# First version of the full DLRM tower in raw Bass: embedding gathers, transposes, per-sample Gram products, a DRAM relayout and a three-layer MLP, on five hand-synchronised engine programs

A Trainium2 kernel in raw Bass, reviewed for correctness before it was run.

## The reference

~~~python
import numpy as np
import jax
import jax.numpy as jnp
def _softmax(x, axis=-1):
    return jax.nn.softmax(x, axis=axis)
def _gelu(x):
    return jax.nn.gelu(x, approximate=True)
def _silu(x):
    return jax.nn.silu(x)
def _sigmoid(x):
    return jax.nn.sigmoid(x)
def _layernorm(x, axis=-1, eps=1e-05):
    m = jnp.mean(x, axis=axis, keepdims=True)
    v = jnp.var(x, axis=axis, keepdims=True)
    return (x - m) / jnp.sqrt(v + eps)
def _scatter_add(tgt, idx, src, axis=0):
    return tgt.at[idx].add(src)
def _segment_sum(src, seg, n):
    return jax.ops.segment_sum(src, seg, n)
kernel_name = 'mk_dlrm_tower_d1_rec_r8_bba43b'
def setup_inputs(seed: int=0):
    np.random.seed(seed)
    _w = jnp.asarray
    def _rec_inputs():
        import jax
        import jax.numpy as jnp
        _tk = jax.random.key(seed)
        ids = jnp.stack([jax.random.randint(jax.random.fold_in(_tk, 200 + f), (2048,), 0, v, jnp.int32) for f, v in enumerate([1250, 12500, 125000, 1250, 1000, 1000, 1250, 1250, 1250, 1250, 1000, 1000, 1250, 12500, 1250, 1000, 1000, 1000, 1000, 1250, 1000, 1000, 1250, 1250, 12500, 12500])], axis=1)
        tbl_0 = 0.05 * jax.random.normal(jax.random.fold_in(_tk, 500 + 0), (1250, 128), jnp.float32)
        tbl_1 = 0.05 * jax.random.normal(jax.random.fold_in(_tk, 500 + 1), (12500, 128), jnp.float32)
        tbl_2 = 0.05 * jax.random.normal(jax.random.fold_in(_tk, 500 + 2), (125000, 128), jnp.float32)
        tbl_3 = 0.05 * jax.random.normal(jax.random.fold_in(_tk, 500 + 3), (1250, 128), jnp.float32)
        tbl_4 = 0.05 * jax.random.normal(jax.random.fold_in(_tk, 500 + 4), (1000, 128), jnp.float32)
        tbl_5 = 0.05 * jax.random.normal(jax.random.fold_in(_tk, 500 + 5), (1000, 128), jnp.float32)
        tbl_6 = 0.05 * jax.random.normal(jax.random.fold_in(_tk, 500 + 6), (1250, 128), jnp.float32)
        tbl_7 = 0.05 * jax.random.normal(jax.random.fold_in(_tk, 500 + 7), (1250, 128), jnp.float32)
        tbl_8 = 0.05 * jax.random.normal(jax.random.fold_in(_tk, 500 + 8), (1250, 128), jnp.float32)
        tbl_9 = 0.05 * jax.random.normal(jax.random.fold_in(_tk, 500 + 9), (1250, 128), jnp.float32)
        tbl_10 = 0.05 * jax.random.normal(jax.random.fold_in(_tk, 500 + 10), (1000, 128), jnp.float32)
        tbl_11 = 0.05 * jax.random.normal(jax.random.fold_in(_tk, 500 + 11), (1000, 128), jnp.float32)
        tbl_12 = 0.05 * jax.random.normal(jax.random.fold_in(_tk, 500 + 12), (1250, 128), jnp.float32)
        tbl_13 = 0.05 * jax.random.normal(jax.random.fold_in(_tk, 500 + 13), (12500, 128), jnp.float32)
        tbl_14 = 0.05 * jax.random.normal(jax.random.fold_in(_tk, 500 + 14), (1250, 128), jnp.float32)
        tbl_15 = 0.05 * jax.random.normal(jax.random.fold_in(_tk, 500 + 15), (1000, 128), jnp.float32)
        tbl_16 = 0.05 * jax.random.normal(jax.random.fold_in(_tk, 500 + 16), (1000, 128), jnp.float32)
        tbl_17 = 0.05 * jax.random.normal(jax.random.fold_in(_tk, 500 + 17), (1000, 128), jnp.float32)
        tbl_18 = 0.05 * jax.random.normal(jax.random.fold_in(_tk, 500 + 18), (1000, 128), jnp.float32)
        tbl_19 = 0.05 * jax.random.normal(jax.random.fold_in(_tk, 500 + 19), (1250, 128), jnp.float32)
        tbl_20 = 0.05 * jax.random.normal(jax.random.fold_in(_tk, 500 + 20), (1000, 128), jnp.float32)
        tbl_21 = 0.05 * jax.random.normal(jax.random.fold_in(_tk, 500 + 21), (1000, 128), jnp.float32)
        tbl_22 = 0.05 * jax.random.normal(jax.random.fold_in(_tk, 500 + 22), (1250, 128), jnp.float32)
        tbl_23 = 0.05 * jax.random.normal(jax.random.fold_in(_tk, 500 + 23), (1250, 128), jnp.float32)
        tbl_24 = 0.05 * jax.random.normal(jax.random.fold_in(_tk, 500 + 24), (12500, 128), jnp.float32)
        tbl_25 = 0.05 * jax.random.normal(jax.random.fold_in(_tk, 500 + 25), (12500, 128), jnp.float32)
        _rk = jax.random.fold_in(_tk, 7)
        r_dense_features = -0.000520686 + 1.00062 * jax.random.normal(jax.random.fold_in(_rk, 101), (2048, 128), jnp.float32)
        W_top1 = 0.0405887 * jax.random.normal(jax.random.fold_in(_tk, 801), (607, 512), jnp.float32)
        W_top2 = 0.0441942 * jax.random.normal(jax.random.fold_in(_tk, 802), (512, 256), jnp.float32)
        W_top3 = 0.0625 * jax.random.normal(jax.random.fold_in(_tk, 803), (256, 1), jnp.float32)
        b_top1 = jnp.zeros((512,), jnp.float32)
        b_top2 = jnp.zeros((256,), jnp.float32)
        return (r_dense_features, ids, tbl_0, tbl_1, tbl_2, tbl_3, tbl_4, tbl_5, tbl_6, tbl_7, tbl_8, tbl_9, tbl_10, tbl_11, tbl_12, tbl_13, tbl_14, tbl_15, tbl_16, tbl_17, tbl_18, tbl_19, tbl_20, tbl_21, tbl_22, tbl_23, tbl_24, tbl_25, W_top1, b_top1, W_top2, b_top2, W_top3)
    r_dense_features, ids, tbl_0, tbl_1, tbl_2, tbl_3, tbl_4, tbl_5, tbl_6, tbl_7, tbl_8, tbl_9, tbl_10, tbl_11, tbl_12, tbl_13, tbl_14, tbl_15, tbl_16, tbl_17, tbl_18, tbl_19, tbl_20, tbl_21, tbl_22, tbl_23, tbl_24, tbl_25, W_top1, b_top1, W_top2, b_top2, W_top3 = _rec_inputs()
    def _L0_rec_setup():
        import jax, jax.numpy as jnp
        import numpy as np
        NUM_SPARSE = 26
        EMBED_DIM = 128
        BATCH = 2048
        key = jax.random.key(seed)
        k1, k2 = jax.random.split(key)
        dense_features = jax.random.normal(k1, (BATCH, EMBED_DIM), dtype=jnp.float32)
        sparse_features = jax.random.normal(k2, (BATCH, NUM_SPARSE, EMBED_DIM), dtype=jnp.float32)
        return {'dense_features': dense_features, 'sparse_features': sparse_features}
    _L0_rec_all = _L0_rec_setup()
    _L0_rec_in = {k: v for k, v in _L0_rec_all.items() if k in ()}
    del _L0_rec_all
    return {'r_dense_features': r_dense_features, 'ids': ids, 'tbl_0': tbl_0, 'tbl_1': tbl_1, 'tbl_2': tbl_2, 'tbl_3': tbl_3, 'tbl_4': tbl_4, 'tbl_5': tbl_5, 'tbl_6': tbl_6, 'tbl_7': tbl_7, 'tbl_8': tbl_8, 'tbl_9': tbl_9, 'tbl_10': tbl_10, 'tbl_11': tbl_11, 'tbl_12': tbl_12, 'tbl_13': tbl_13, 'tbl_14': tbl_14, 'tbl_15': tbl_15, 'tbl_16': tbl_16, 'tbl_17': tbl_17, 'tbl_18': tbl_18, 'tbl_19': tbl_19, 'tbl_20': tbl_20, 'tbl_21': tbl_21, 'tbl_22': tbl_22, 'tbl_23': tbl_23, 'tbl_24': tbl_24, 'tbl_25': tbl_25, 'W_top1': W_top1, 'b_top1': b_top1, 'W_top2': W_top2, 'b_top2': b_top2, 'W_top3': W_top3}
def reference(r_dense_features, ids, tbl_0, tbl_1, tbl_2, tbl_3, tbl_4, tbl_5, tbl_6, tbl_7, tbl_8, tbl_9, tbl_10, tbl_11, tbl_12, tbl_13, tbl_14, tbl_15, tbl_16, tbl_17, tbl_18, tbl_19, tbl_20, tbl_21, tbl_22, tbl_23, tbl_24, tbl_25, W_top1, b_top1, W_top2, b_top2, W_top3):
    import jax
    import jax.numpy as jnp
    def _L0_rec_ref(dense_features, sparse_features):
        import jax, jax.numpy as jnp
        import numpy as np
        NUM_SPARSE = 26
        EMBED_DIM = 128
        BATCH = 2048
        F = NUM_SPARSE + 1
        combined = jnp.concatenate([dense_features[:, None, :], sparse_features], axis=1)
        interactions = jnp.einsum('bfd,bgd->bfg', combined, combined)
        iu, ju = jnp.triu_indices(F, k=1)
        interactions_flat = interactions[:, iu, ju]
        return jnp.concatenate([dense_features, interactions_flat], axis=1)
    e = jnp.stack([tbl_0[ids[:, 0]], tbl_1[ids[:, 1]], tbl_2[ids[:, 2]], tbl_3[ids[:, 3]], tbl_4[ids[:, 4]], tbl_5[ids[:, 5]], tbl_6[ids[:, 6]], tbl_7[ids[:, 7]], tbl_8[ids[:, 8]], tbl_9[ids[:, 9]], tbl_10[ids[:, 10]], tbl_11[ids[:, 11]], tbl_12[ids[:, 12]], tbl_13[ids[:, 13]], tbl_14[ids[:, 14]], tbl_15[ids[:, 15]], tbl_16[ids[:, 16]], tbl_17[ids[:, 17]], tbl_18[ids[:, 18]], tbl_19[ids[:, 19]], tbl_20[ids[:, 20]], tbl_21[ids[:, 21]], tbl_22[ids[:, 22]], tbl_23[ids[:, 23]], tbl_24[ids[:, 24]], tbl_25[ids[:, 25]]], axis=1)
    z = _L0_rec_ref(r_dense_features, e)
    z = z.reshape(z.shape[0], -1)
    h = jnp.concatenate([z, r_dense_features], axis=1)
    h = jnp.maximum(h @ W_top1 + b_top1, 0.0)
    h = jnp.maximum(h @ W_top2 + b_top2, 0.0)
    y = h @ W_top3
    return y
_drawn_inputs = setup_inputs
def setup_inputs(seed=0):
    import zlib
    import numpy as np
    out = dict(_drawn_inputs(seed))
    spreads = {'b_top1': (0.0, 0.1), 'b_top2': (0.0, 0.1)}
    factors = {}
    for name, (base, spread) in spreads.items():
        noise = np.random.default_rng([zlib.crc32(name.encode()), seed]).standard_normal(out[name].shape)
        drawn = base * np.exp(spread * noise) if base else spread * noise
        out[name] = jnp.asarray(drawn.astype(out[name].dtype))
    for name, factor in factors.items():
        out[name] = (out[name] * factor).astype(out[name].dtype)
    return out
~~~

## The kernel

A first version; none has passed the check yet.

The kernel computes the whole tower in fp32, four 128-sample tiles per turn and two tiles per MLP pass. GpSimd gathers embedding rows, TensorE transposes them to put the feature dimension on partitions, and one 27x27 Gram product per sample lands in a column tile of PSUM. The upper triangle goes through a DRAM scratch so that pairs become partitions for the first layer, and the two dense weight blocks are summed once because both multiply the same features. Every engine runs its own loop against monotone semaphores, so gathers, Gram work and the MLP of neighbouring turns overlap.

~~~python
from contextlib import ExitStack
import concourse.bass as bass
from concourse import mybir
P = 128
F32 = mybir.dt.float32
U32 = mybir.dt.uint32
ALU = mybir.AluOpType
ACT = mybir.ActivationFunctionType
QUAD = 32
NJ = P // QUAD
PAIR = 2
SLOTS = 2 * PAIR
GROUP = 4
DMA = 16
def build_dlrm(nc, dense, ids, tables, w1, b1, w2, b2, w3, out):
    B, D = dense.shape
    NT = len(tables)
    F = NT + 1
    N1, N2 = w1.shape[1], w2.shape[1]
    C1, C2 = N1 // P, N2 // P
    NPAIR = F * (F - 1) // 2
    TURNS = B // (P * SLOTS)
    COLS = PAIR * P
    QT = QUAD * PAIR
    HALF = QUAD // 2
    GROUPS = -(-F // GROUP)
    assert D == P and B == TURNS * P * SLOTS and (GROUPS * SLOTS) % 2 == 0
    chunks, rows, at = [[0, 0]], [], 0
    for f in range(F - 1):
        n = F - 1 - f
        if chunks[-1][1] + n > P:
            chunks.append([at, 0])
        rows.append((f, n, len(chunks) - 1, chunks[-1][1]))
        chunks[-1][1] += n
        at += n
    ZC = len(chunks)
    assert at == NPAIR
    with ExitStack() as ctx:
        def sb(name, shape, dt=F32):
            return ctx.enter_context(nc.sbuf_tensor(name, shape, dt))
        def ps(name, shape):
            return ctx.enter_context(nc.psum_tensor(name, shape, F32))
        def sem(name):
            return ctx.enter_context(nc.semaphore(name))
        idx = sb("idx", [P, SLOTS, NT], U32)
        rows_sb = sb("rows_sb", [P, SLOTS, F, D])
        xt = sb("xt", [P, SLOTS, P, F])
        gram_sb = sb("gram_sb", [P, 2, F, QT])
        z_sb = sb("z_sb", [P, 2, ZC, COLS])
        w1z = sb("w1z", [P, ZC, N1])
        w1d = sb("w1d", [P, 2, N1])
        w1s = sb("w1s", [P, N1])
        w2_sb = sb("w2_sb", [P, C1, N2])
        w3_sb = sb("w3_sb", [P, C2])
        b1_sb = sb("b1_sb", [P, C1])
        b2_sb = sb("b2_sb", [P, C2])
        h1 = sb("h1", [P, C1, COLS])
        h2 = sb("h2", [P, C2, COLS])
        y_sb = sb("y_sb", [1, 2, COLS])
        ones = sb("ones", [P, P])
        ident = sb("ident", [P, P])
        turn_ps = ps("turn_ps", [P, 2, 512])
        gram_ps = ps("gram_ps", [P, 2, 512])
        mlp_ps = ps("mlp_ps", [P, 2, 512])
        y_ps = ps("y_ps", [P, 512])
        weights_in = sem("weights_in")
        w1s_ready = sem("w1s_ready")
        ones_ready = sem("ones_ready")
        ident_ready = sem("ident_ready")
        gram_cleared = sem("gram_cleared")
        idx_in = [sem(f"idx_in{s}") for s in range(SLOTS)]
        dense_in = [sem(f"dense_in{s}") for s in range(SLOTS)]
        gathered = [sem(f"gathered{s}") for s in range(SLOTS)]
        turned = sem("turned")
        xt_by = [sem("xt_by_act"), sem("xt_by_dve")]
        gram_ready = sem("gram_ready")
        gram_copied = sem("gram_copied")
        z_out = [sem("z_out0"), sem("z_out1")]
        z_in = [sem("z_in0"), sem("z_in1")]
        mlp_ready = sem("mlp_ready")
        mlp_copied = sem("mlp_copied")
        y_ready = sem("y_ready")
        y_copied = sem("y_copied")
        y_out = [sem("y_out0"), sem("y_out1")]
        z_dram = nc.dram_tensor("z_dram", (2, F, F, NJ, QT), F32, kind="Internal").ap()
        out_v = out.rearrange("(i a j q) o -> i j a (q o)", a=PAIR, j=NJ, q=QUAD)
        xt_pair = xt[:, :, :, :].rearrange("d (h a) (j q) f -> d h f j a q", a=PAIR, j=NJ)
        w1s_c = w1s[:, :].rearrange("d (p c) -> d c p", c=C1)
        w1z_c = w1z[:, :, :].rearrange("d k (p c) -> d k c p", c=C1)
        w2_c = w2_sb[:, :, :].rearrange("d k (p c) -> d k c p", c=C2)
        NW = ZC + 6
        block = ctx.enter_context(nc.Block())
        def group_index(s, g):
            return GROUPS * s + g
        def before(bank, k, S):
            return S * (GROUPS * SLOTS // 2) + (k + 1 - bank) // 2
        @block.sync
        def _(sp):
            def load_tile(S, s, first):
                t = S * SLOTS + s
                if not first:
                    sp.wait_ge(gathered[s], S * (DMA * NT))
                sp.dma_start(idx[:, s, :], ids[bass.ds(t * P, P), :].bitcast(U32)).then_inc(idx_in[s], DMA)
                if not first:
                    sp.wait_ge(turned, (S - 1) * (GROUPS * SLOTS) + GROUPS * (s + 1))
                sp.dma_start(rows_sb[:, s, 0, :], dense[bass.ds(t * P, P), :]).then_inc(dense_in[s], DMA)
            def move_z(S, h, first):
                sp.wait_ge(gram_copied, S * (2 * SLOTS) + 2 * PAIR * (h + 1))
                if not first:
                    sp.wait_ge(z_in[h], S * (DMA * len(rows)))
                for j in range(NJ):
                    sp.dma_start(z_dram[h, :, :, j, :], gram_sb[j * QUAD:j * QUAD + F, h, :, :]).then_inc(z_out[h], DMA)
                sp.wait_ge(z_out[h], (S + 1) * (DMA * NJ))
                if not first:
                    sp.wait_ge(mlp_ready, (2 * S + h - 2) * (C1 + C2) + C1)
                for f, n, c, p0 in rows:
                    sp.dma_start(z_sb[p0:p0 + n, h, c, :],
                                 z_dram[h, f, f + 1:F, :, :].rearrange("g j q -> g (j q)")).then_inc(z_in[h], DMA)
            def store_y(S, h):
                sp.wait_ge(y_copied, 2 * S + h + 1)
                sp.dma_start(out_v[bass.ds(2 * S + h, 1)],
                             y_sb[0:1, h, :].rearrange("o (j a q) -> o j a q", j=NJ, a=PAIR)).then_inc(y_out[h], DMA)
            for s in range(SLOTS):
                load_tile(0, s, True)
            for a, b in ((w1d[:, 0, :], w1[0:D, :]), (w1d[:, 1, :], w1[D + NPAIR:2 * D + NPAIR, :]),
                         (w2_sb[:, :, :], w2.rearrange("(p c) n -> p c n", c=C1)),
                         (w3_sb[:, :], w3.rearrange("(p c) o -> p (c o)", c=C2)),
                         (b1_sb[:, :], b1.rearrange("(p c) -> p c", c=C1)),
                         (b2_sb[:, :], b2.rearrange("(p c) -> p c", c=C2))):
                sp.dma_start(a, b).then_inc(weights_in, DMA)
            for c, (r0, n) in enumerate(chunks):
                sp.dma_start(w1z[0:n, c, :], w1[D + r0:D + r0 + n, :]).then_inc(weights_in, DMA)
            def pair(S, h, first, last):
                if not last:
                    for a in range(PAIR):
                        load_tile(S + 1, h * PAIR + a, False)
                move_z(S, h, first)
            pair(0, 0, True, False)
            pair(0, 1, True, False)
            store_y(0, 0)
            with sp.Fori(1, TURNS - 1) as S:
                pair(S, 0, False, False)
                store_y(S - 1, 1)
                pair(S, 1, False, False)
                store_y(S, 0)
            pair(TURNS - 1, 0, False, True)
            store_y(TURNS - 2, 1)
            pair(TURNS - 1, 1, False, True)
            store_y(TURNS - 1, 0)
            store_y(TURNS - 1, 1)
            for h in range(2):
                sp.wait_ge(y_out[h], TURNS * DMA)
        @block.gpsimd
        def _(gp):
            gp.memset(ones[:, :], 1.0).then_inc(ones_ready, 1)
            gp.wait_ge(ones_ready, 1)
            gp.affine_select(ident[:, :], ones[:, :], pattern=[[-1, P]], compare_op=ALU.is_equal, fill=0.0,
                             base=0, channel_multiplier=1).then_inc(ident_ready, 1)
            def gather(S, s, first):
                gp.wait_ge(idx_in[s], (S + 1) * DMA)
                if not first:
                    gp.wait_ge(turned, (S - 1) * (GROUPS * SLOTS) + GROUPS * (s + 1))
                    gp.nop(nofuse=True)
                for f in range(NT):
                    gp.indirect_dma_start(
                        out=rows_sb[:, s, f + 1, :], out_offset=None, in_=tables[f],
                        in_offset=bass.IndirectOffsetOnAxis(ap=idx[:, s, f:f + 1], axis=0)
                    ).then_inc(gathered[s], DMA)
            for s in range(SLOTS):
                gather(0, s, True)
            with gp.Fori(1, TURNS) as S:
                for s in range(SLOTS):
                    gather(S, s, False)
        def copy_turned(eng, copy, bank, S, s):
            for g in range(GROUPS):
                k = group_index(s, g)
                if k % 2 == bank:
                    n = min(GROUP, F - g * GROUP)
                    eng.wait_ge(turned, S * (GROUPS * SLOTS) + k + 1)
                    copy(xt[:, s, :, g * GROUP:g * GROUP + n].rearrange("d p f -> d f p"),
                         turn_ps[:, bank, 0:n * P].rearrange("d (f p) -> d f p", p=P)).then_inc(xt_by[bank], 1)
        @block.scalar
        def _(act):
            def mlp(S, h, first):
                U = C1 + C2
                base = S * (2 * U) + h * U
                for u in range(U):
                    act.wait_ge(mlp_ready, base + u + 1)
                    dst, bias = (h1[:, u, :], b1_sb[:, u:u + 1]) if u < C1 else (h2[:, u - C1, :], b2_sb[:, u - C1:u - C1 + 1])
                    act.activation(dst, mlp_ps[:, u % 2, 0:COLS], ACT.Relu, bias=bias).then_inc(mlp_copied, 1)
                act.wait_ge(y_ready, 2 * S + h + 1)
                if not first:
                    act.wait_ge(y_out[h], S * DMA)
                act.copy(y_sb[0:1, h, :], y_ps[0:1, 0:COLS]).then_inc(y_copied, 1)
            def front(S, h):
                for a in range(PAIR):
                    copy_turned(act, act.copy, 0, S, h * PAIR + a)
            act.wait_ge(weights_in, NW * DMA)
            front(0, 0)
            front(0, 1)
            mlp(0, 0, True)
            front(1, 0)
            mlp(0, 1, True)
            front(1, 1)
            mlp(1, 0, False)
            with act.Fori(2, TURNS) as S:
                front(S, 0)
                mlp(S - 1, 1, False)
                front(S, 1)
                mlp(S, 0, False)
            mlp(TURNS - 1, 1, False)
        @block.vector
        def _(dve):
            for b in range(2):
                dve.memset(gram_ps[:, b, 0:HALF * F], 0.0).then_inc(gram_cleared, 1)
            def tile(S, s, first):
                h, a = s // PAIR, s % PAIR
                copy_turned(dve, dve.tensor_copy, 1, S, s)
                if a == 0 and not first:
                    dve.wait_ge(z_out[h], S * (DMA * NJ))
                for b in range(2):
                    dve.wait_ge(gram_ready, S * (2 * SLOTS) + 2 * s + b + 1)
                    q0 = a * QUAD + b * HALF
                    dve.tensor_copy(gram_sb[:, h, :, q0:q0 + HALF],
                                    gram_ps[:, b, 0:HALF * F].rearrange("p (q g) -> p g q", g=F)
                                    ).then_inc(gram_copied, 1)
            tile(0, 0, True)
            dve.wait_ge(weights_in, NW * DMA)
            dve.tensor_tensor(w1s[:, :], w1d[:, 0, :], w1d[:, 1, :], ALU.add).then_inc(w1s_ready, 1)
            for s in range(1, SLOTS):
                tile(0, s, True)
            with dve.Fori(1, TURNS) as S:
                for s in range(SLOTS):
                    tile(S, s, False)
        @block.tensor
        def _(pe):
            def turn(S, s, first):
                pe.wait_ge(gathered[s], (S + 1) * (DMA * NT))
                pe.wait_ge(dense_in[s], (S + 1) * DMA)
                for g in range(GROUPS):
                    k = group_index(s, g)
                    bank = k % 2
                    if not (first and k < 2):
                        pe.wait_ge(xt_by[bank], before(bank, k, S))
                    n = min(GROUP, F - g * GROUP)
                    for i in range(n):
                        mm = pe.transpose(turn_ps[:, bank, i * P:(i + 1) * P],
                                          rows_sb[:, s, g * GROUP + i, :], ident[:, :])
                    mm.then_inc(turned, 1)
            def grams(S, s, first):
                for bank in range(2):
                    pe.wait_ge(xt_by[bank], before(bank, group_index(s, GROUPS), S))
                for b in range(2):
                    if not (first and s == 0):
                        pe.wait_ge(gram_copied, S * (2 * SLOTS) + 2 * s + b - 1)
                    for q in range(HALF):
                        for j in range(NJ):
                            p = j * QUAD + b * HALF + q
                            mm = pe.matmul(gram_ps[j * QUAD:j * QUAD + F, b, q * F:(q + 1) * F],
                                           xt[:, s, p, :], xt[:, s, p, :], start=True, stop=True,
                                           tile_position=(0, j * QUAD))
                    mm.then_inc(gram_ready, 1)
            def front(S, h, first):
                for a in range(PAIR):
                    turn(S, h * PAIR + a, first)
                    grams(S, h * PAIR + a, first)
            def mlp(S, h, first):
                U = C1 + C2
                base = S * (2 * U) + h * U
                pe.wait_ge(z_in[h], (S + 1) * (DMA * len(rows)))
                for u in range(U):
                    if not (first and u < 2):
                        pe.wait_ge(mlp_copied, base + u - 1)
                    o = mlp_ps[:, u % 2, 0:COLS]
                    if u < C1:
                        for c, (r0, n) in enumerate(chunks):
                            pe.matmul(o, w1z_c[0:n, c, u, :], z_sb[0:n, h, c, :], start=(c == 0), stop=False)
                        mm = pe.matmul(o, w1s_c[:, u, :], xt_pair[:, h, 0, :, :, :], start=False, stop=True)
                    else:
                        if u == C1:
                            pe.wait_ge(mlp_copied, base + C1)
                        for c in range(C1):
                            mm = pe.matmul(o, w2_c[:, c, u - C1, :], h1[:, c, :], start=(c == 0), stop=(c == C1 - 1))
                    mm.then_inc(mlp_ready, 1)
                pe.wait_ge(mlp_copied, base + U)
                if not first:
                    pe.wait_ge(y_copied, 2 * S + h)
                for c in range(C2):
                    mm = pe.matmul(y_ps[0:1, 0:COLS], w3_sb[:, c:c + 1], h2[:, c, :], start=(c == 0), stop=(c == C2 - 1))
                mm.then_inc(y_ready, 1)
            pe.wait_ge(ident_ready, 1)
            pe.wait_ge(gram_cleared, 2)
            front(0, 0, True)
            front(0, 1, True)
            pe.wait_ge(weights_in, NW * DMA)
            pe.wait_ge(w1s_ready, 1)
            mlp(0, 0, True)
            with pe.Fori(1, TURNS) as S:
                front(S, 0, False)
                mlp(S - 1, 1, False)
                front(S, 1, False)
                mlp(S, 0, False)
            mlp(TURNS - 1, 1, False)
def kernel(**inputs):
    import numpy as np
    import concourse.bacc as bacc
    from concourse.bass_utils import run_bass_kernel_spmd as run
    nc = bacc.Bacc("TRN2", target_bir_lowering=False, num_devices=1)
    arrays, aps = {}, {}
    for name, a in inputs.items():
        a = np.ascontiguousarray(a)
        arrays["in_" + name] = a
        aps[name] = nc.dram_tensor("in_" + name, a.shape, mybir.dt.from_np(a.dtype), kind="ExternalInput").ap()
    B, NT = inputs["ids"].shape
    out = nc.dram_tensor("out", (B, 1), F32, kind="ExternalOutput").ap()
    build_dlrm(nc, aps["r_dense_features"], aps["ids"], [aps[f"tbl_{i}"] for i in range(NT)],
               aps["W_top1"], aps["b_top1"], aps["W_top2"], aps["b_top2"], aps["W_top3"], out)
    r = run(nc, [arrays], core_ids=[0])
    return r.results[0]["out"]
~~~

## The check

The check is the build for the chip, then a run in the instruction-level simulator with its race detector on. The run must end, and the outputs must be finite and agree with the reference within bounds. The ways it can end:

A. it passes
B. a data race: two accesses to the same memory (SBUF, PSUM or DRAM) that nothing orders, a PSUM bank conflict among them
C. a semaphore race: a wait that different increments can meet, or an increment or clear that is not ordered with a wait and can change what the wait sees
D. deadlock or hang: instructions wait on each other for ever, whether the build finds the cycle, the simulator stops, or the run times out
E. NaN or inf turns up in an output or on the way
F. wrong values: finite, but they differ from the reference by more than the check allows
G. a read of memory that was never written or still holds another tile's data, or an access out of bounds
H. the build refuses the kernel: no space, an operand or instruction that the hardware rules do not allow, or a check of the builder such as low-precision accumulation
I. the chip stops the program with an error

## The review, before the run

Sizes: TURNS=4, F=27, GROUPS=7, ZC=3 with chunks of 120, 126 and 105 rows (351 in all), C1=4, C2=2, COLS=256. SBUF comes to about 157 KB per partition, under the usable 208 KiB. PSUM takes 2+2+2+1 = 7 banks.

**Transposes and `xt`.** Group k = 7s+g uses bank k%2. ScalarE drains the even groups and VectorE the odd ones. `before` gives 14S + k/2 for even k and 14S + (k-1)/2 for odd k, exactly the earlier drains of that bank. `grams` asks for all drains below 7(s+1).

`xt` slots of half h are rewritten only after `turned` from `front(S, h)`. TensorE issues that after `mlp(S-1, h)` for both halves, and matmuls complete in order. ScalarE and VectorE write interleaved but disjoint columns of `xt`; a detector that compared bounding ranges would object, one that compares bytes would not.

**Gram banks.** Use number n = 8S+2s+b waits for `gram_copied` >= n-1, the drain of use n-2 in the same bank. VectorE reads all 128 partitions, though only 27 of each quadrant are written. The initial memset covers the rest, and `gram_cleared` >= 2 orders it before TensorE. Every product has start and stop set, so clearing the written-bits drops no partial sum: the Trainium skill, "PSUM — Partial Sum Buffer", says the clear touches bits and leaves data. Quadrant 96 holds 27 partitions, and its column position matches its output partition.

**Relayout.** `move_z` waits for `gram_copied` >= 8S+4(h+1). It then waits for the earlier 26 loads (`z_in[h]` >= 416S) before overwriting `z_dram[h]`, and for its own four stores before reading. `z_sb[h]` is overwritten only after `mlp_ready` reaches (2S+h-2)*6+4, the end of layer one of `mlp(S-1, h)`. VectorE waits for `z_out[h]` >= 64S before reusing `gram_sb[h]`.

**Shared DMA counts.** Every wait is for the full total of its batch: 416 per gather batch, 64 per store batch, 416 per load batch, 9*16 for weights. The next batch cannot start before the consumer has passed. The Trainium skill, "DMA: Bandwidth & Descriptors", warns about partial counts; none is used here.

**Loads.** The `idx` reload waits for `gathered[s]` >= 416S. Dense loads and gathers wait for `turned` >= 28(S-1)+7(s+1).

**MLP.** U=6 is even, so bank parity carries across passes and `base + u - 1` protects the bank's previous use. Layer two waits for `base + C1`, the last layer for `base + U`. `y_ps` waits for `y_copied` >= 2S+h, and `y_sb` waits for `y_out[h]` >= 16S.

**Progress.** TensorE and ScalarE follow the same order: front(S,0), mlp(S-1,1), front(S,1), mlp(S,0). SP's loop covers S=1,2. It preloads turn S+1 before each move, stores y(S-1,1) before moving z(S,1), and finishes turn 3 outside. Each SP wait depends on work earlier in TensorE order, so no cycle appears. The totals end at 4 stores per `y_out[h]`.

**Layouts.** `z_sb` columns run (j, a, q), as do `xt_pair[:, h, 0]`, `y_sb` and `out_v`. Hidden unit p*4+u matches `b1_sb` and the rows of `w2_sb`; p*2+c matches `b2_sb` and `w3_sb`. Triangle order matches `triu_indices`. Rows 0..127 and 479..606 of `w1` both multiply dense.

**Numerics and uninitialised reads.** All arithmetic is fp32. Only `[0:n]` of each weight and z chunk is read, and the last transpose group reads three blocks.

**Least trusted.** Builder acceptance is weakest: the three-free-dimension moving operand `xt_pair[:, h, 0, :, :, :]` against a flat 256-column output, `tile_position` given alone, and many register-valued waits inside `Fori`. Four dimensions fit an operand and the element counts agree.

A 0.65, B 0.09, C 0.04, D 0.05, E 0.01, F 0.03, G 0.02, H 0.10, I 0.01

Forecast: A

## The result

The version passed the check.

## Why

The result shows that this version builds, ends without a reported race, and agrees with the reference. No earlier try and no run with a part left out is shown, so which lines are essential is read from the code. Every slip below is not run.

**PSUM banks used in turn.** Gram use n = 8S+2s+b waits on `pe.wait_ge(gram_copied, S * (2 * SLOTS) + 2 * s + b - 1)`, which is n-1. That covers use n-2, the last one in the same bank. VectorE's program order covers it too: `grams` waits on `xt_by[1]` for this tile's transposes, which VectorE copies after the previous tile's gram drains. A threshold one lower would leave the bank to that order alone. For the transposes, `before` counts exactly the earlier drains of the bank: for S=0, k=8, bank 0 it gives 4, for groups 0, 2, 4 and 6.

**Sixteen products in one quadrant of a bank.** Each has `start=True, stop=True`, so clearing the written-bits loses no partial sum. VectorE reads 128 partitions, but the products fill 27 of every 32. `dve.memset(gram_ps[:, b, 0:HALF * F], 0.0)` makes the other five readable. Without it, that read would touch PSUM that was never written.

**Layer one to layer two.** At u=4 the bank wait asks only for `base + 3`, which covers h1 chunks 0 to 2. The extra `pe.wait_ge(mlp_copied, base + C1)` covers chunk 3. Without it, the second layer could read chunk 3 unwritten in the first pass and stale later.

**The DRAM relayout.** `sp.wait_ge(z_out[h], (S + 1) * (DMA * NJ))` asks for all four stores before the 26 loads begin. Being on the same queue would not order them. Without the wait, the loads could read unwritten or old scratch.

**Reuse of `z_dram`, `z_sb` and `gram_sb`.** These look like the riskiest buffers, yet TensorE's program order already covers them. `front(S, h)` always follows `mlp(S-1, h)`, which waited for `z_in[h]`. The Trainium skill, "TensorE: Matmul & The Clock Gate", says matmuls complete in program order. The `gram_copied` wait in `move_z` therefore already implies that the older loads landed and the older first layer finished. The later waits on `z_in[h]` and `mlp_ready` there, and VectorE's wait on `z_out[h]`, repeat that order. Whether the race detector would accept the kernel without them is not run.

**Reuse of gather and output buffers.** Gathers and dense loads into slot s wait for `turned` at 28(S-1)+7(s+1), the end of that slot's transposes one turn earlier. `act.wait_ge(y_out[h], S * DMA)` keeps `y_sb` until its store has landed.

**Counts on DMA semaphores.** Totals per batch are 416, 64, 416 and 144, with 16 for each `idx`, dense and output transfer, and each consumer waits for the whole total. The next batch starts only after its consumer has passed, so no increment of it can meet an older wait.

**Values.** Stored columns run (j, a, q) in `z_sb`, `xt_pair` and `out_v`. Swapping a and j in `xt_pair` alone would keep its 256 columns and pair samples wrongly. Adding the two dense blocks of `w1` is exact algebra with one extra fp32 rounding.

The evidence does not give the size of the error or the margin to the bounds.

## On a chip

A simulator pass leaves open the chip's timing, and whether real concurrency among column tiles, gathers and drains shows anything that the simulator does not model; nothing shown settles that. Stale written-bits from an earlier kernel should not matter to the matmuls, because by the code every accumulation group opens with `start=True`. The code passes no such flag to the fp32 transposes; the simulated run, which uses each of their banks 56 times, agrees with the reference, and nothing shown tests them on a chip. VectorE's reuse of `xt` after the first layer has read it rests, through `turned`, on the in-order completion cited above; `z_dram`, `z_sb` and `gram_sb` also have the explicit waits.

## The review in hindsight

The forecast was right. The deciding step was counting each reuse in numbers, such as "waits for `gram_copied` >= n-1, the drain of use n-2 in the same bank", and then walking TensorE, ScalarE and SP through the same order to rule out a cycle.

Two doubts were left open and the result closed them. The detector did not object to ScalarE and VectorE writing interleaved columns of `xt`. The builder accepted the moving operand `xt_pair[:, h, 0, :, :, :]` and the register-valued waits, which held the largest share of the remaining probability.

The review rightly credits `mlp_ready`, `z_in[h]` and `z_out[h]` with protecting `z_sb`, `z_dram` and `gram_sb` from the previous turn. It does not note that `gram_copied` in `move_z` and `gram_ready` on VectorE already imply this through TensorE's order. The conclusion is unaffected, but the map of load-bearing waits is less sharp than it could be.

It also skips the identity build, where `gp.wait_ge(ones_ready, 1)` orders the memset before the select. It does not check the `bitcast(U32)` on the ids either, which is harmless because the ids are non-negative.

## What to carry to other kernels

In a hand-synchronised pipeline, number the uses of each buffer across all trips and check that the waits cover the last use of that same bank or slot. Check separately where a bank wait is weaker than the data dependence, as at the first unit of a second layer. For a DMA that reads what other DMAs wrote, wait for the full total of the writes, because sharing a queue does not order them. When tiles fill only part of a PSUM quadrant, make sure that a full-width drain reads nothing unwritten.
